# A change to a kernel

A Trainium2 kernel in Tile. Each change is traced through the code before it is run; then its result is given, and at the end why.

## The inputs

The reference program's inputs, by name, type and shape:

~~~text
L0_attn_x: float32 [8, 512, 128]
L0_attn_Wq: float32 [128, 128]
L0_attn_Wk: float32 [128, 128]
L0_attn_Wv: float32 [128, 1024]
L0_attn_Wo: float32 [1024, 128]
L0_ffn_w_gate: float32 [128, 8]
L0_ffn_c_fc: float32 [8, 128, 384]
L0_ffn_c_proj: float32 [8, 192, 128]
L1_attn_Wq: float32 [128, 128]
L1_attn_Wk: float32 [128, 128]
L1_attn_Wv: float32 [128, 128]
L1_attn_Wb: float32 [4, 128]
L1_attn_Wdec: float32 [4, 128]
L1_attn_Wmix: float32 [4, 128]
L1_attn_mix_bias: float32 [4]
L1_attn_wq_conv: float32 [128, 4]
L1_attn_wk_conv: float32 [128, 4]
L1_attn_wv_conv: float32 [128, 4]
L1_attn_onorm_w: float32 [32]
L1_attn_Wo: float32 [128, 128]
L1_ffn_wqkv: float32 [2, 128, 1536]
L1_ffn_q_scale: float32 [2, 64]
L1_ffn_k_scale: float32 [2, 64]
L1_ffn_wo: float32 [2, 512, 128]
L1_ffn_ln_g: float32 [2, 128]
L1_ffn_ln_b: float32 [2, 128]
L1_ffn_w1: float32 [2, 128, 682]
L1_ffn_b1: float32 [2, 682]
L1_ffn_w2: float32 [2, 341, 128]
L1_ffn_b2: float32 [2, 128]
~~~

## The kernel

This version passes the check below. Parts that the changes do not touch are left out, as marked.

~~~python
from contextlib import ExitStack
import numpy as np
import concourse.bass as bass
import concourse.tile as tile
from concourse import mybir
from concourse.masks import make_identity
F32 = mybir.dt.float32
F32R = mybir.dt.float32r
BF16 = mybir.dt.bfloat16
I32 = mybir.dt.int32
AF = mybir.ActivationFunctionType
ALU = mybir.AluOpType
AX = mybir.AxisListType
PSUM = bass.MemoryType.PSUM
DRAM = bass.MemoryType.DRAM
P = 128
B, T, D = 8, 512, 128
N = B * T
NT = N // P
TPB = T // P
NEG = -1.0e30
def bc(ap, axis, n):
    u = ap.unsqueeze(axis)
    shape = list(u.shape)
    shape[axis] = n
    return u.to_broadcast(shape)
def strided(ap, dims):
    return bass.AP(tensor=ap.tensor, offset=ap.offset, ap=[list(ap.ap[0])] + [list(d) for d in dims])
def token_rows(ap, b):
    return ap[b * T : (b + 1) * T, :].rearrange("(t p) d -> p t d", p=P)
class Consts:
    def __init__(self, nc, pool):
        self.ident = pool.tile([P, P], F32, name="ident")
        make_identity(nc, self.ident)
        self.ones = pool.tile([P, P], F32, name="ones")
        nc.vector.memset(self.ones, 1.0)
def rsqrt_bits(nc, pool, v, tag, bufs=2):
    n = v.shape[-1]
    y = pool.tile(list(v.shape), F32, name=f"rqy_{tag}", tag=f"rqy{n}", bufs=bufs)
    h = pool.tile(list(v.shape), F32, name=f"rqh_{tag}", tag=f"rqh{n}")
# ... lines 41 to 49 left out
def layernorm_tokens(nc, pool, src, dst, tiles, tag, on_act=False):
    n = len(tiles)
    st = pool.tile([P, n, nc.vector.BN_STATS_DIM], F32, name=f"lnst_{tag}", tag="lnst")
    mv = pool.tile([P, n, 2], F32, name=f"lnmv_{tag}", tag="lnmv")
# ... lines 54 to 56 left out
    rs = pool.tile([P, n], F32, name=f"lnrs_{tag}", tag="lnrs")
    nc.vector.tensor_scalar(rs, mv[:, :, 1], 1e-5, None, ALU.add)
    rs = rsqrt_bits(nc, pool, rs, tag)
    if on_act:
        nb = pool.tile([P, n], F32, name=f"lnnb_{tag}", tag="lnnb")
# ... lines 62 to 71 left out
def moe_logits(nc, psum, xnT, wg, lg, b):
    ps = psum.tile([P, 4, 8], F32, name=f"lg_ps{b}", tag="w")
    for k in range(4):
        t = 4 * b + k
        nc.tensor.matmul(ps[:, k, :], lhsT=xnT[:, t * P : (t + 1) * P], rhs=wg, start=True, stop=True)
    nc.scalar.copy(lg[:, 4 * b : 4 * b + 4, :], ps)
def data_dep(tc, ins, before, reason):
    tc.add_manual_dep(
        ins.ins, before.ins.name, mybir.DependencyInfo(mybir.DependencyClass.Sync, mybir.DependencyReason.DATA),
        reason=reason,
    )
def moe_route(nc, pool, lg, tmps, psum, cst):
    E, CAP = 8, 512
    tmps = [t.rearrange("p (k t e) -> p k t e", k=2, e=E) for t in tmps]
    mx = pool.tile([P, NT], F32, name="r_mx")
# ... lines 87 to 90 left out
    sm = pool.tile([P, NT], F32, name="r_sm")
# ... lines 92 to 98 left out
    nc.vector.tensor_tensor(key, lg, bc(mx, 2, E), ALU.subtract)
    nc.vector.tensor_scalar(tmp, p, float(np.finfo(np.float32).tiny), None, ALU.is_ge)
    nc.vector.tensor_tensor(key, key, tmp, ALU.mult)
    nc.vector.tensor_scalar(tmp, tmp, 1000.0, -1000.0, ALU.mult, ALU.add)
# ... lines 103 to 112 left out
    msk = tmps[2][:, 0]
    nc.vector.tensor_scalar(msk, rank, 2.0, None, ALU.is_lt)
    before = pool.tile([P, P], F32, name="before")
    nc.gpsimd.memset(before, 1.0)
# ... lines 117 to 120 left out
    both = psum.tile([P, 2, NT, E], F32, name="pre_ps", tag="w")
# ... lines 122 to 132 left out
    valid = cnt
    nc.vector.tensor_scalar(valid, pos, float(CAP), None, ALU.is_lt)
    nc.vector.tensor_tensor(p, p, valid, ALU.mult)
    base_i = pool.tile([P, E], I32, name="r_basei")
    nc.gpsimd.iota(base_i, [[CAP, E]], base=0, channel_multiplier=0)
    base = pool.tile([P, E], F32, name="r_base")
# ... lines 139 to 141 left out
    for k in range(2):
        nc.vector.tensor_scalar(msk, rank, float(k), None, ALU.is_equal)
        wk = pool.tile([P, NT], F32, name=f"r_w{k}")
        sl = pool.tile([P, NT], F32, name=f"r_slot{k}")
        vl = pool.tile([P, NT], F32, name=f"r_vl{k}")
# ... lines 147 to 149 left out
        off = pool.tile([P, NT], F32, name=f"r_off{k}")
        nc.vector.tensor_scalar(off, vl, -65536.0, 65536.0, ALU.mult, ALU.add)
        nc.vector.tensor_tensor(off, off, sl, ALU.add)
        si = pool.tile([P, NT], I32, name=f"r_si{k}")
        nc.vector.tensor_copy(si, off)
        nc.vector.tensor_tensor(sl, sl, vl, ALU.mult)
        gi = pool.tile([P, NT], I32, name=f"r_gi{k}")
# ... lines 157 to 161 left out
def moe_send(nc, tc, sidx, xn, tab, zeroed, sent, ts):
    for t in ts:
        for k in range(2):
            ins = nc.gpsimd.indirect_dma_start(
                out=tab[:],
                out_offset=bass.IndirectOffsetOnAxis(ap=sidx[k][:, t : t + 1], axis=0),
                in_=xn[:, t, :],
                in_offset=None,
                bounds_check=8 * 512 - 1,
                oob_is_err=False,
# ... lines 172 to 177 left out
def moe_experts(nc, tc, pool, psum, cst, tab, sent, tab2, c_fc, c_proj, experts):
    for e in experts:
        cfc = pool.tile([P, 384], F32, name=f"cfc{e}", tag="cfc")
        nc.sync.dma_start(out=cfc, in_=c_fc[e])
        cp0 = pool.tile([P, P], F32, name=f"cp0_{e}", tag="cp0")
        nc.sync.dma_start(out=cp0, in_=c_proj[e, 0:P, :])
        cp1 = pool.tile([64, P], F32, name=f"cp1_{e}", tag="cp1")
        nc.sync.dma_start(out=cp1, in_=c_proj[e, P:192, :])
        rows = slice(e * 512, (e + 1) * 512)
        xe = pool.tile([P, 4, P], F32, name=f"xe{e}", tag="xe")
# ... lines 188 to 190 left out
        tp = psum.tile([P, 4, P], F32, name=f"xe_ps{e}", tag="w")
        for t in range(4):
            tc.keep_in_program_order(nc.tensor.transpose(tp[:, t, :], xe[:, t, :], cst.ident))
        xeT = pool.tile([P, 512], F32, name=f"xeT{e}", tag="xeT")
        nc.scalar.copy(xeT, tp.rearrange("p t d -> p (t d)"))
        ms = []
        for c0, n in ((0, P), (P, 64)):
            aps = psum.tile([P, 512], F32, name=f"ea{e}_{c0}", tag="w")
            nc.tensor.matmul(aps[:n], lhsT=cfc[:, c0 : c0 + n], rhs=xeT, start=True, stop=True)
            sa = pool.tile([P, 512], F32, name=f"esa{e}_{c0}", tag="esa")
            nc.scalar.activation(sa[:n], aps[:n], AF.Silu)
            gps = psum.tile([P, 512], F32, name=f"eg{e}_{c0}", tag="w")
            nc.tensor.matmul(gps[:n], lhsT=cfc[:, 192 + c0 : 192 + c0 + n], rhs=xeT, start=True, stop=True)
            m = pool.tile([P, 512], F32, name=f"em{e}_{c0}", tag=f"em{c0}")
            nc.vector.tensor_tensor(m[:n], gps[:n], sa[:n], ALU.mult)
            ms.append(m)
        ops = psum.tile([P, 4, P], F32, name=f"eo{e}", tag="w")
# ... lines 208 to 211 left out
        oe = pool.tile([P, 4, P], F32, name=f"oe{e}", tag="xe")
        nc.vector.tensor_copy(oe, ops)
        nc.sync.dma_start(out=tab2[rows, :].rearrange("(t p) d -> p t d", p=P), in_=oe)
def moe_gather(nc, pool, tab2, gidx, q):
    g = pool.tile([P, 2, 4, P], F32, name=f"g{q}", tag="g")
    for t in range(4):
        for k in range(2):
            nc.gpsimd.indirect_dma_start(
                out=g[:, k, t, :],
                out_offset=None,
                in_=tab2[:],
                in_offset=bass.IndirectOffsetOnAxis(ap=gidx[k][:, 4 * q + t : 4 * q + t + 1], axis=0),
            )
    return g
def moe_combine(nc, tc, g, wts, gate, q):
    for t in range(4):
        T4 = 4 * q + t
        tc.keep_in_program_order(
            nc.vector.tensor_scalar(gate[:, T4, :], g[:, 0, t, :], wts[0][:, T4 : T4 + 1], None, ALU.mult)
        )
        nc.vector.scalar_tensor_tensor(
            gate[:, T4, :], g[:, 1, t, :], wts[1][:, T4 : T4 + 1], gate[:, T4, :], ALU.mult, ALU.add
        )
class Attn0:
    def __init__(self, nc, ctx, tc, cst, wpool, dram, zeros, ones, Wq, Wk, Wv, Wo):
        self.nc, self.tc, self.cst = nc, tc, cst
        self.wqk = wpool.tile([P, 2, P], F32, name="wqk0")
        nc.scalar.dma_start(out=self.wqk[:, 0, :], in_=Wq)
        nc.scalar.dma_start(out=self.wqk[:, 1, :], in_=Wk)
        self.wv = wpool.tile([P, 1024], F32, name="wv0")
        self.wo = wpool.tile([P, 8, P], F32, name="wo0")
        nc.scalar.dma_start(out=self.wv, in_=Wv)
        self.Wo, self.zeros, self.ones = Wo, zeros, ones
        self.mask = wpool.tile([P, 512], BF16, name="mask0")
# ... lines 246 to 255 left out
        maskT = wpool.tile([P, P], F32, name="maskT0")
# ... lines 257 to 266 left out
        self.maskT = wpool.tile([P, P], BF16, name="maskT0b")
        nc.vector.tensor_copy(self.maskT, maskT)
        self.identb = wpool.tile([P, P], BF16, name="ident0b")
        nc.vector.tensor_copy(self.identb, cst.ident)
        self.qk_d, self.m_d = [], []
        for n in range(2):
            m_d = dram.tile([2, 8, T], F32, name=f"m_d{n}")
            self.m_d.append(m_d)
            self.qk_d.append([])
            for m in range(2):
                self.qk_d[n].append(dram.tile([P, 4, T], F32, name=f"qk_d{n}_{m}"))
        self.constant_rows(0)
        self.r_d = [dram.tile([2, 4 * T], F32, name=f"r_d{n}") for n in range(4)]
        self.vp = ctx.enter_context(tc.tile_pool(name="a0v", bufs=2))
        self.qk = ctx.enter_context(tc.tile_pool(name="a0qk", bufs=2))
        self.sk = ctx.enter_context(tc.tile_pool(name="a0sk", bufs=2))
        self.pt = ctx.enter_context(tc.tile_pool(name="a0pt", bufs=2))
        self.cx = ctx.enter_context(tc.tile_pool(name="a0cx", bufs=1))
        self.sm = ctx.enter_context(tc.tile_pool(name="a0sm", bufs=4))
        self.psm = ctx.enter_context(tc.tile_pool(name="a0psm", bufs=2, space=PSUM))
        self.pss = ctx.enter_context(tc.tile_pool(name="a0pss", bufs=3, space=PSUM))
        self.psc = ctx.enter_context(tc.tile_pool(name="a0psc", bufs=2, space=PSUM))
    def constant_rows(self, n):
        for m in range(2):
            self.nc.sync.dma_start(out=self.qk_d[n][m][:, 3, :], in_=(self.zeros, self.ones)[m])
    def output_weights(self):
        for e in range(2):
            for G in range(2):
                self.nc.sync.dma_start(
                    out=self.wo[64 * e : 64 * e + 64, 4 * G : 4 * G + 4, :],
                    in_=self.Wo.rearrange("(G e i d) n -> G e d i n", G=2, e=2, i=4)[G, e],
                )
    def values(self, psum, xnT, b, hf):
        nc = self.nc
        vb = self.vp.tile([P, 4, 8, 65], F32, name=f"vb{b}_{hf}", tag="vb")
        nc.vector.memset(vb[:, :, :, 64:65], 1.0)
        for t in range(4):
            ps = psum.tile([P, 512], F32, name=f"v_ps{b}_{t}_{hf}", tag="w")
# ... lines 305 to 313 left out
    def stack(self, psum, xnT, b):
        nc = self.nc
        self.st = []
        for m in range(2):
            hl = self.qk.tile([P, 2, T], F32R, name=f"hl{b}_{m}", tag="hl")
            pool, tag = (self.pss, "s") if b == 0 else (psum, "w")
            ps = pool.tile([P, T], F32, name=f"qk_ps{b}_{m}", tag=tag)
# ... lines 321 to 327 left out
            s = self.sk.tile([P, 4, T], F32R, name=f"{'QK'[m]}S{b}", tag="QK"[m])
# ... lines 329 to 336 left out
    def maxima(self, b, g, st, mxs):
        nc = self.nc
        q, k = st
        for qb in range(4):
            w = (qb + 1) * P
            for i in range(4):
                rows = slice(32 * i, 32 * i + 32)
                pool, tag = (self.psm, "m")
                if b == 0 and g < 2:
                    pool, tag = ((self.psm, "m"), (self.pss, "s"), (self.psc, "c"), (self.pss, "s"))[i]
                s = pool.tile([P, 512], F32, name=f"s{b}_{g}_{qb}_{i}", tag=tag)
# ... lines 348 to 350 left out
                jk = self.sm.tile([P, 512], BF16, name=f"jk{b}_{g}_{qb}_{i}", tag="jk", bufs=2)
# ... lines 352 to 362 left out
    def place_maxima(self, psum, b, hf, st, mxs):
        nc, cst = self.nc, self.cst
        ps = psum.tile([8, T], F32, name=f"m_ps{b}_{hf}", tag="w")
        for qb in range(4):
            nc.tensor.transpose(ps[:, qb * P : (qb + 1) * P], mxs[:, qb, :], cst.ident)
        mh = self.qk.tile([8, 2, T], F32R, name=f"mh{b}_{hf}", tag="hl")
# ... lines 369 to 377 left out
    PTC = (0, 512, 1024, 896)
    @staticmethod
    def head(hp, e):
        return 8 * (hp // 4) + hp % 4 + 4 * e
    def probs(self, b, hp, st):
        nc = self.nc
        q, k = st
        pt = self.pt.tile([P, 2, 1280], F32, name=f"pt{b}_{hp}", tag="pt")
        sc = float(8.0**-0.5)
        def block(s, c0, e, j):
            h = self.head(hp, e)
            g, i = h // 4, h % 4
            rows = slice(32 * i, 32 * i + 32)
            w = 512 - j * P
            nc.tensor.matmul(
                s[:, c0 : c0 + w], lhsT=k[rows, g, j * P : (j + 1) * P], rhs=q[rows, g, j * P : T],
                start=True, stop=False,
            )
            nc.tensor.matmul(s[:, c0 : c0 + P], lhsT=self.identb, rhs=self.maskT, start=False, stop=True)
        for e in range(2):
            for n, js in enumerate(((0,), (1, 3))):
                s = self.pss.tile([P, 512], F32, name=f"st{b}_{hp}_{e}_{n}", tag="s")
# ... lines 400 to 402 left out
        s = self.pss.tile([P, 2, 256], F32, name=f"st{b}_{hp}_2", tag="s")
# ... lines 404 to 407 left out
    def weigh(self, b, hp, pt, vb, U):
        nc = self.nc
        for e in range(2):
            h = self.head(hp, e)
            c = self.psc.tile([65, T], F32, name=f"c{b}_{h}", tag="c")
# ... lines 413 to 422 left out
    def normalize(self, b, quad, U):
# ... lines 424 to 426 left out
        rc = self.sm.tile([P, 16], F32, name=f"rc{b}_{quad}", tag="rc")
# ... lines 428 to 430 left out
        R = self.cx.tile([64, 4, T], F32, name=f"R{b}_{quad}", tag="R")
        nc.sync.dma_start(out=R, in_=d[1:2, :].rearrange("o (e t) -> o e t", e=4).to_broadcast([64, 4, T]))
        ctxT = self.cx.tile([P, 2, T], F32, name=f"ctxT{b}_{quad}", tag="ctxT", bufs=4)
# ... lines 434 to 439 left out
    def project(self, psum, b, ctx):
        nc = self.nc
        sps = self.psc.tile([P, 4, P], F32, name=f"so_ps{b}", tag="c")
        for hp in range(8):
            for t in range(4):
                nc.tensor.matmul(
                    sps[:, t, :],
                    lhsT=ctx[hp // 2][:, hp % 2, t * P : (t + 1) * P],
                    rhs=self.wo[:, hp, :],
                    start=(hp == 0 and t == 0),
                    stop=(hp == 7 and t == 3),
                )
        s = self.cx.tile([P, 4, P], F32, name=f"s0_{b}", tag="s0", bufs=2)
        nc.vector.tensor_copy(s, sps)
        return s
    def run(self, psum, xnT, after, extra):
        steps = [(b, hp) for b in range(B) for hp in range(8)]
        sts, mx, vbs = {}, {}, {}
        def stack(b):
            sts[b] = self.stack(psum, xnT, b)
        def maxima(b, g):
            hf = g // 2
            if g % 2 == 0:
                mx[hf] = self.sm.tile([P, 4, 8], F32, name=f"mxs{b}_{hf}", tag="mxs", bufs=2)
            self.maxima(b, g, sts[b], mx[hf])
            if g % 2 == 1:
                self.place_maxima(psum, b, hf, sts[b], mx[hf])
        def values(b, hf):
            vbs[b, hf] = self.values(psum, xnT, b, hf)
# ... lines 469 to 482 left out
        for n, (b, hp) in enumerate(steps):
            cur = pt
            if n + 1 < len(steps):
                b1, hp1 = steps[n + 1]
                pt = self.probs(b1, hp1, sts[b1])
            if hp == 1 and b > 0:
                values(b, 1)
            if hp == 0 and b > 0:
                maxima(b, 3)
            if b + 1 < B:
# ... lines 493 to 498 left out
            if hp % 2 == 0:
                U = self.cx.tile([65, 4, T], F32, name=f"U{b}_{hp}", tag="U", bufs=2)
# ... lines 501 to 505 left out
            extra(n)
            if hp == 3 and b > 0:
                after(b - 1, self.project(psum, b - 1, old))
        after(B - 1, self.project(psum, B - 1, old))
def layer0(nc, tc, cst, a, xin, x1, dram, early):
    with ExitStack() as ctx, ExitStack() as done:
        big = ctx.enter_context(tc.tile_pool(name="l0big", bufs=1))
        psum = ctx.enter_context(tc.tile_pool(name="l0ps", bufs=1, space=PSUM))
        wp = ctx.enter_context(tc.tile_pool(name="l0w", bufs=1))
        xrp = ctx.enter_context(tc.tile_pool(name="l0x", bufs=2))
        rp = done.enter_context(tc.tile_pool(name="l0r", bufs=1, side="right"))
        lp = done.enter_context(tc.tile_pool(name="l0ln", bufs=1, side="right"))
        ep = done.enter_context(tc.tile_pool(name="l0e", bufs=1, side="right"))
        gp = done.enter_context(tc.tile_pool(name="l0g", bufs=2, side="right"))
        tp = done.enter_context(tc.tile_pool(name="l0t", bufs=1, side="right"))
        xn = big.tile([P, NT, D], F32, name="xn0")
        xnT = tp.tile([P, N], F32, name="xnT0")
        zero = ep.tile([P, 4, P], F32, name="zero", tag="xe")
        nc.vector.memset(zero, 0.0)
        ones = ep.tile([P, T], F32, name="one", tag="xeT")
        nc.vector.memset(ones, 1.0)
        tab = dram.tile([4096, D], F32, name="tab")
        tab2 = dram.tile([4096, D], F32, name="tab2")
# ... lines 529 to 533 left out
        wg = rp.tile([P, 8], F32, name="wg")
        lg = rp.tile([P, NT, 8], F32, name="lg")
        nc.sync.dma_start(out=wg, in_=a["L0_ffn_w_gate"])
        def normalized(q):
            layernorm_tokens(nc, lp, xn, xn, list(range(4 * q, 4 * q + 4)), f"a{q}", q > 0)
            ps = psum.tile([P, 4, P], F32, name=f"xnT_ps{q}", tag="w")
            for k in range(4):
                nc.tensor.transpose(ps[:, k, :], xn[:, 4 * q + k, :], cst.ident)
            nc.scalar.copy(xnT[:, q * 512 : (q + 1) * 512], ps.rearrange("p k d -> p (k d)"))
# ... lines 543 to 546 left out
        SEND, COMBINE = 8, 34
        EXPERTS = list(range(17, 33, 2))
        LATER = (COMBINE + 9 - 11 + 7) // 8
        def extra(n):
# ... lines 551 to 566 left out
            elif n < 8:
                moe_logits(nc, psum, xnT, wg, lg, n)
                if n == 7:
                    tmps = [ep.tile([P, T], F32, name=f"route_{g}", tag=g) for g in ("esa", "em0", "em128", "xeT")]
# ... lines 571 to 582 left out
            if n == COMBINE + 9:
# ... lines 584 to 586 left out
                for b in range(LATER):
                    s = at.cx.tile([P, 4, P], F32, name=f"s0_{b}r", tag="s0", bufs=2)
                    nc.gpsimd.dma_start(out=s, in_=token_rows(x1, b))
                    release(b, s)
            if n == 58:
                done.close()
                early(0, psum)
            elif 58 < n < 64:
                early(n - 58, psum)
        def release(b, s):
            xr = xrp.tile([P, 4, D], F32, name=f"xr{b}", tag="xr")
            nc.gpsimd.dma_start(out=xr, in_=token_rows(xin, b))
            nc.gpsimd.tensor_tensor(s, s, gate[:, 4 * b : 4 * b + 4, :], ALU.mult)
            nc.gpsimd.tensor_tensor(xr, xr, s, ALU.add)
            nc.gpsimd.dma_start(out=token_rows(x1, b), in_=xr)
        def after(b, s):
            if b < LATER:
                nc.sync.dma_start(out=token_rows(x1, b), in_=s)
            else:
                release(b, s)
        at.run(psum, xnT, after, extra)
class Delta:
    NB = 2
    NC = 16
    def __init__(self, nc, ctx, tc, cst, psum, xT_d, s1_d):
        self.nc, self.cst, self.psum, self.xT_d, self.s1_d = nc, cst, psum, xT_d, s1_d
        wp = ctx.enter_context(tc.tile_pool(name="dw", bufs=1, reuse_waits="tile"))
        self.gp = ctx.enter_context(tc.tile_pool(name="dg", bufs=1, reuse_waits="tile"))
        self.sp = ctx.enter_context(tc.tile_pool(name="dz", bufs=2, reuse_waits="tile"))
        self.px = ctx.enter_context(tc.tile_pool(name="dpx", bufs=1, reuse_waits="tile", space=PSUM))
        self.wp = wp
    def weights(self, a):
        nc, cst, psum, gp, wp = self.nc, self.cst, self.psum, self.gp, self.wp
        self.w = wp.tile([P, 3, P], F32, name="d_w")
        self.cw = wp.tile([P, 3, 4], F32, name="d_cw")
        wps = psum.tile([P, 4, P], F32, name="dw_ps", tag="d")
        for k, nm in enumerate("qkv"):
            nat = gp.tile([P, P], F32, name=f"d_nat{nm}", tag="d_nat", bufs=1)
# ... lines 625 to 627 left out
        nc.vector.tensor_copy(self.w, wps[:, 0:3, :])
        nc.vector.tensor_scalar(self.cw, self.cw, 0.5, None, ALU.mult)
        small = gp.tile([12, P], F32, name="d_small")
        for k, nm in enumerate(("Wb", "Wmix", "Wdec")):
            nc.sync.dma_start(out=small[4 * k : 4 * k + 4, :], in_=a[f"L1_attn_{nm}"])
        ps = psum.tile([P, 4, P], F32, name="dws_ps", tag="d")
        nc.tensor.transpose(ps[:, 0, 0:12], small, cst.ident[0:12, 0:12])
        self.wbm = wp.tile([P, 4, 32], F32, name="d_wbm")
        nc.vector.memset(self.wbm, 0.0)
        nc.vector.tensor_copy(self.wbm[:, :, 0:2], ps[:, 0, 0:8].rearrange("p (k h) -> p h k", k=2))
        self.wdec = wp.tile([P, 4, 32], F32, name="d_wdecT")
        nc.vector.tensor_copy(self.wdec, bc(ps[:, 0, 8:12], 2, 32))
        self.bias = wp.tile([P, 1], F32, name="d_bias")
        nc.vector.memset(self.bias, 0.0)
        for h in range(4):
            nc.sync.dma_start(out=self.bias[32 * h + 1 : 32 * h + 2, :], in_=a["L1_attn_mix_bias"][:, h : h + 1])
        nc.vector.tensor_scalar(self.bias, self.bias, 0.5, None, ALU.mult)
        nat = gp.tile([P, P], F32, name="d_nato", tag="d_nat", bufs=1)
        nc.sync.dma_start(out=nat, in_=a["L1_attn_Wo"])
        on = wp.tile([P, 1], F32, name="d_on")
        for h in range(4):
            nc.sync.dma_start(out=on[32 * h : 32 * h + 32, :], in_=a["L1_attn_onorm_w"])
        ps = psum.tile([P, 4, P], F32, name="dwo_ps", tag="d")
        nc.tensor.transpose(ps[:, 0, :], nat, cst.ident)
        self.wo = wp.tile([P, P], F32, name="d_wo")
        nc.vector.tensor_scalar(self.wo, ps[:, 0, :], on, 0.5, ALU.mult, ALU.mult)
        self.strict = wp.tile([P, 32], F32, name="d_strict")
        self.incl = wp.tile([P, 32], F32, name="d_incl")
# ... lines 656 to 667 left out
    def run(self):
        for g in range(B // self.NB):
            yield from self._prepare(g)
            yield from self._scan(g)
    def _prepare(self, g):
        nc, cst, gp, sp, psum = self.nc, self.cst, self.gp, self.sp, self.psum
        NB, NC = self.NB, self.NC
        def state(nm):
            return gp.tile([P, NB, T], F32, name=f"d_{nm}{g}", tag=f"d_{nm}")
        def scratch(nm, tag):
            return gp.tile([P, NB, T], F32, name=f"d_{nm}{g}", tag=f"d_s{tag}")
        def blocks(dst, src):
            nc.vector.transpose(dst, src)
        xp = gp.tile([P, NB, T], F32, name=f"d_xp{g}", tag="d_xp")
# ... lines 682 to 685 left out
        for m, dst in enumerate((qT, kraw, vT)):
            raw = scratch(f"raw{m}", 2 + m % 2)
            for bl in range(NB):
                ps = psum.tile([P, T], F32, name=f"d_pr{g}_{m}_{bl}", tag="d")
                nc.tensor.matmul(ps, lhsT=self.w[:, m, :], rhs=xp[:, bl, :], start=True, stop=True)
                nc.scalar.copy(raw[:, bl, :], ps)
            yield
            nc.gpsimd.tensor_scalar(dst, raw, self.cw[:, m, 3:4], None, ALU.mult)
            for j in range(1, 4):
                nc.vector.scalar_tensor_tensor(
# ... lines 696 to 706 left out
        ss = sp.tile([P, 2, NB * NC], F32, name=f"d_ss{g}", tag="ss")
        for m, src in enumerate((q_c, k_c)):
# ... lines 709 to 712 left out
            )
        nc.vector.tensor_scalar(ss, ss, 1e-6, None, ALU.add)
        self.rn = rsqrt_bits(nc, sp, ss, f"dn{g}")
        yield
        bmT, gam = scratch("bmT", 2), scratch("gam", 3)
        for bl in range(NB):
            for w, dst, bias in ((self.wbm, bmT, self.bias), (self.wdec, gam, 0.0)):
                ps = psum.tile([P, T], F32, name=f"d_gps{g}_{bl}", tag="d")
# ... lines 721 to 739 left out
        beta = sp.tile([P, NB * NC], F32, name=f"d_beta{g}", tag="beta")
        nc.vector.tensor_scalar(beta, bm[:, :, 0], 0.5, 0.5, ALU.mult, ALU.add)
        mix = sp.tile([P, NB * NC], F32, name=f"d_mix{g}", tag="mix")
        nc.vector.tensor_scalar(mix, bm[:, :, 1], 0.5, 0.5, ALU.mult, ALU.add)
        c1 = sp.tile([P, NB * NC], F32, name=f"d_c1{g}", tag="c1")
# ... lines 745 to 751 left out
        A = scratch("A", 0)
        for dst, rt, nm in ((A, kT, "A"), (A2T, qT, "A2")):
            for bl in range(NB):
                ps = psum.tile([P, NC, 32], F32, name=f"d_{nm}ps{g}_{bl}", tag="d")
# ... lines 756 to 793 left out
        Y = gp.tile([P, NB * NC, 16], F32, name=f"d_Y{g}", tag="d_s1T", bufs=1)
        yps = psum.tile([P, NB * NC, 16], F32, name=f"d_yps{g}", tag="d")
# ... lines 796 to 802 left out
        wps = psum.tile([P, NB * NC, 16], F32, name=f"d_wps{g}", tag="d")
# ... lines 804 to 812 left out
    def _scan(self, g):
        nc, cst, gp, sp, psum = self.nc, self.cst, self.gp, self.sp, self.psum
        NB, NC = self.NB, self.NC
        qT, kT, k_c, v_c, em_c, TT, A2T, mix, c1 = self.t
        hds = [slice(32 * h, 32 * h + 32) for h in range(4)]
        o = gp.tile([P, NB, NC, 32], F32, name=f"d_o{g}", tag="d_s0")
        S = sp.tile([P, NB, 32], F32, name=f"d_S{g}", tag="S")
        nc.vector.memset(S, 0.0)
        for c in range(NC):
            cols = slice(32 * c, 32 * c + 32)
            if c % 4 == 0:
                XO = self.px.tile([P, 8, NB, 32], F32, name=f"d_X{g}_{c}", tag="X")
                X, O = XO[:, 0:3], XO[:, 4:8]
            R = sp.tile([P, NB, 32], F32, name=f"d_R{g}_{c}", tag="R")
# ... lines 827 to 833 left out
            U = sp.tile([P, NB, 32], F32, name=f"d_U{g}_{c}", tag="U")
# ... lines 835 to 846 left out
            S1 = sp.tile([P, NB, 32], F32, name=f"d_S{g}_{c}", tag="S")
            nc.vector.tensor_tensor(S1, S, X[:, 2], ALU.add)
            S = S1
# ... lines 850 to 862 left out
        sq = gp.tile([P, NB * NC, 32], F32, name=f"d_osq{g}", tag="d_s3")
        nc.scalar.activation(sq, o3, AF.Square)
        ms = sp.tile([P, NB * NC], F32, name=f"d_ms{g}", tag="ms")
# ... lines 866 to 870 left out
        oT = gp.tile([P, NB, T], F32, name=f"d_oT{g}", tag="d_s1")
        nc.vector.transpose(oT.rearrange("p b t -> p (b t)"), o.rearrange("p b c d -> p (b c d)"))
        yield
        for bl in range(NB):
            ps = psum.tile([P, T], F32, name=f"d_wo{g}_{bl}", tag="d")
            nc.tensor.matmul(ps, lhsT=self.wo, rhs=oT[:, bl, :], start=True, stop=True)
            s = gp.tile([P, T], F32, name=f"d_s1{g}_{bl}", tag="d_s1T", bufs=1)
# ... lines 878 to 880 left out
HID = 341
HCH = ((0, P), (P, P), (2 * P, HID - 2 * P))
def rotary_tables():
    half = np.arange(0, 64, 2, dtype=np.float32)
    inv = np.float32(1.0) / np.float32(10000.0) ** (half / np.float32(64))
    t = np.arange(T, dtype=np.float32)
    fr = t[:, None] * inv[None, :]
    fr = np.concatenate([fr, fr], axis=-1).astype(np.float64)
    scale = ((half.astype(np.float64) + 25.6) / 89.6)[None, :] ** ((t - T // 2) / 32.0)[:, None].astype(np.float64)
    scale = np.concatenate([scale, scale], axis=-1)
    cos = np.cos(fr)
    sin = np.sin(fr)
    sin[:, 32:] *= -1.0
    return np.stack([cos * scale, sin * scale, cos / scale, sin / scale]).astype(np.float32)
class Ffn:
    def __init__(self, nc, ctx, tc, cst, a):
        self.nc, self.cst, self.a = nc, cst, a
        self.cp = ctx.enter_context(tc.tile_pool(name="fc", bufs=1, side="right"))
        self.wp = ctx.enter_context(tc.tile_pool(name="fw", bufs=1, side="right"))
        self.band = [self.cp.tile([P, P], F32, name=f"f_band{k}") for k in range(2)]
# ... lines 901 to 911 left out
        self.mean = self.cp.tile([P, P], F32, name="f_mean")
        nc.vector.memset(self.mean, 1.0 / D)
    def pools(self, ctx, tc, psum):
        self.psum = psum
        self.bp = ctx.enter_context(tc.tile_pool(name="fb", bufs=2, reuse_waits="tile"))
        self.tp = ctx.enter_context(tc.tile_pool(name="ft", bufs=2, reuse_waits="tile"))
        self.pss = ctx.enter_context(tc.tile_pool(name="fpss", bufs=1, reuse_waits="tile", space=PSUM))
    def attention_weights(self, l, lp, psum, tag, bufs=1):
        nc, a, wp, cst = self.nc, self.a, self.wp, self.cst
        if l == 0:
            self.wqkv = wp.tile([P, 2, 1536], F32R, name="f_wqkv")
            self.tab = wp.tile([P, 4, 4, 64], F32, name="f_tab")
        for m in range(3):
            c = slice(512 * m, 512 * m + 512)
            raw = lp.tile([P, T], F32, name=f"f_wraw{l}_{m}", tag="x1")
# ... lines 927 to 930 left out
        qk = wp.tile([1, P], F32, name=f"f_qkw{l}", tag=f"qk{l}")
        nc.sync.dma_start(out=qk[:, 0:64], in_=a["L1_ffn_q_scale"][l])
        nc.sync.dma_start(out=qk[:, 64:128], in_=a["L1_ffn_k_scale"][l])
        nc.vector.tensor_scalar(qk[:, 0:64], qk[:, 0:64], 8.0, None, ALU.mult)
        ps = psum.tile([P, P], F32, name=f"f_qkps{l}", tag=tag, bufs=bufs)
        nc.tensor.matmul(ps, lhsT=cst.ones[0:1, :], rhs=qk, start=True, stop=True)
# ... lines 937 to 939 left out
    def output_weights(self, l):
        self.wo = self.wp.tile([P, 4, P], F32, name=f"f_wo{l}", tag="wo")
        self.nc.sync.dma_start(out=self.wo, in_=self.a["L1_ffn_wo"][l].rearrange("(c p) d -> p c d", p=P))
    def forward_weights(self, l):
        nc, a, wp = self.nc, self.a, self.wp
        self.w1 = wp.tile([P, 2 * HID], F32, name=f"f_w1{l}", tag="w1")
        nc.sync.dma_start(out=self.w1, in_=a["L1_ffn_w1"][l])
        self.w2 = wp.tile([P, 3, P], F32, name=f"f_w2{l}", tag="w2")
        self.b1 = wp.tile([P, 6], F32, name=f"f_b1{l}", tag="b1")
        for k, (c0, n) in enumerate(HCH):
            nc.sync.dma_start(out=self.w2[0:n, k, :], in_=a["L1_ffn_w2"][l, c0 : c0 + n, :])
            for hf in range(2):
                c1 = hf * HID + c0
                nc.sync.dma_start(
                    out=self.b1[0:n, 3 * hf + k : 3 * hf + k + 1], in_=a["L1_ffn_b1"][l, c1 : c1 + n, :]
                )
        cols = wp.tile([P, 3], F32, name=f"f_cols{l}", tag="cols")
        for k, nm in enumerate(("ln_g", "ln_b", "b2")):
            nc.sync.dma_start(out=cols[:, k : k + 1], in_=a[f"L1_ffn_{nm}"][l])
        self.lg, lb, self.b2 = cols[:, 0:1], cols[:, 1:2], cols[:, 2:3]
        for hf in range(2):
            for k, (c0, n) in enumerate(HCH):
                c1 = hf * HID + c0
                col = slice(3 * hf + k, 3 * hf + k + 1)
                ps = self.psum.tile([P, 1], F32, name=f"f_b1ps{l}_{hf}_{k}", tag="v", bufs=3)
                nc.tensor.matmul(ps[0:n, :], lhsT=self.w1[:, c1 : c1 + n], rhs=lb, start=True, stop=True)
                nc.vector.tensor_tensor(self.b1[0:n, col], self.b1[0:n, col], ps[0:n, :], ALU.add)
    def add_residual(self, y, b, cols, ps, bias=None):
        nc = self.nc
        for rows, c in ((slice(0, 64), 0), (slice(64, 128), 1)):
            d = y[rows, b, cols.start + c : cols.stop + c]
            if bias is None:
                nc.vector.tensor_tensor(d, ps[rows, :], d, ALU.add)
            else:
                nc.vector.scalar_tensor_tensor(d, ps[rows, :], bias[rows, :], d, ALU.add, ALU.add)
    def project(self, y, l, b, t):
        nc = self.nc
        u = f"{l}_{b}_{t}"
        if t == 0:
            self.yh = self.bp.tile([P, T], F32R, name=f"f_yh{u}", tag="yh")
            self.yl = self.bp.tile([P, T], F32R, name=f"f_yl{u}", tag="yl")
            nc.scalar.copy(self.yh, y[:, b, 0:T])
            nc.gpsimd.tensor_tensor(self.yl, y[:, b, 0:T], self.yh, ALU.subtract)
            self.vlast = self.kTlast = None
        cols = slice(t * P, (t + 1) * P)
        tab = self.tab.rearrange("p (m s) t d -> p m s t d", s=2)
        parts = ((self.yh[:, cols], 0), (self.yl[:, cols], 0), (self.yh[:, cols], 1))
        qk = self.bp.tile([P, 2, 8, 64], F32, name=f"f_qk{u}", tag="qk", bufs=3)
        rs = self.bp.tile([P, 2, 8, 64], F32, name=f"f_rs{u}", tag="rs", bufs=2)
        sq = self.bp.tile([P, 16, 64], F32, name=f"f_sq{u}", tag="sq", bufs=1)
        for m in range(2):
            ps = self.psum.tile([P, 8, 64], F32, name=f"f_p{u}_{m}", tag="q", bufs=2)
# ... lines 992 to 999 left out
        ps = self.psum.tile([P, 512], F32, name=f"f_pv{u}", tag="q", bufs=2)
        for k, (lt, wi) in enumerate(parts):
            nc.tensor.matmul(ps, lhsT=lt, rhs=self.wqkv[:, wi, 1024:1536], start=(k == 0), stop=(k == 2))
        v = self.bp.tile([P, 512], F32, name=f"f_v{u}", tag="v", bufs=4)
        nc.scalar.copy(v, ps)
        v2 = self.bp.tile([P, 512], F32, name=f"f_v2{u}", tag="v2", bufs=3)
        if self.vlast is None:
            nc.gpsimd.memset(v2[0:64, :], 0.0)
        else:
            nc.sync.dma_start(out=v2[0:64, :], in_=self.vlast[64:128, :])
        nc.sync.dma_start(out=v2[64:128, :], in_=v[0:64, :])
        self.vlast = v
        ss = self.tp.tile([P, 16], F32, name=f"f_ss{u}", tag="ss")
        nc.vector.tensor_reduce(ss, sq, AX.X, ALU.add)
        nc.vector.tensor_scalar(ss, ss, 1e-24, None, ALU.max)
        rn = rsqrt_bits(nc, self.tp, ss, f"f{u}", 3)
        d3, r3 = qk.rearrange("p m h d -> p (m h) d"), rs.rearrange("p m h d -> p (m h) d")
        for k in range(2):
            d, e = slice(32 * k, 32 * k + 32), slice(32 - 32 * k, 64 - 32 * k)
            nc.gpsimd.tensor_tensor(d3[:, :, d], d3[:, :, d], r3[:, :, e], ALU.add)
        nc.gpsimd.tensor_tensor(d3, d3, bc(rn, 2, 64), ALU.mult)
        return qk, v2, v
    def scores(self, u, t, qk):
        nc, cst = self.nc, self.cst
        kT = self.bp.tile([P, 4, 192], F32, name=f"f_kT{u}", tag="kT", bufs=2)
        if t == 0:
            nc.gpsimd.memset(kT[:, :, 0:64], 0.0)
        else:
            nc.vector.tensor_copy(kT[:, :, 0:64], self.kTlast[:, :, 128:192])
        self.kTlast = kT
        qT = self.bp.tile([P, 4, P], F32, name=f"f_qT{u}", tag="qT", bufs=2)
        for m, dst in ((1, kT[:, :, 64:192]), (0, qT)):
            ps = self.pss.tile([P, 4, P], F32, name=f"f_tp{u}_{m}", tag="s")
            src = qk[:, m].rearrange("p h d -> p (h d)")
            for c in range(4):
                nc.tensor.transpose(ps[:, c, :], src[:, c * P : (c + 1) * P], cst.ident)
            nc.scalar.copy(dst, ps)
        pr = self.bp.tile([P, 8, P], F32, name=f"f_pr{u}", tag="pr", bufs=3)
        mx = self.tp.tile([P, 8], F32, name=f"f_mx{u}", tag="mx", bufs=3)
        sm = self.tp.tile([P, 8], F32, name=f"f_sm{u}", tag="sm", bufs=3)
        band = self.band[1 if t == 0 else 0]
        for s in range(2):
            sps = self.pss.tile([P, 4, P], F32, name=f"f_s{u}_{s}", tag="s")
            rows = slice(64 * s, 64 * s + 64)
            for c in range(4):
                for w in range(2):
                    nc.tensor.matmul(
                        sps[64 * w : 64 * w + 64, c, :],
                        lhsT=qT[rows, c, 64 * w : 64 * w + 64],
                        rhs=kT[rows, c, 64 * w : 64 * w + P],
                        start=True,
                        stop=True,
                    )
            for c in range(4):
                hh = 4 * s + c
                nc.vector.tensor_tensor_reduce(
                    pr[:, hh, :], sps[:, c, :], band, -1.0, 3.0e38, ALU.add, ALU.min, accum_out=mx[:, hh : hh + 1]
                )
        for hh in range(8):
            col = slice(hh, hh + 1)
            nc.scalar.activation(pr[:, hh, :], pr[:, hh, :], AF.Exp, bias=mx[:, col], scale=-1.0, accum_out=sm[:, col])
        nc.vector.reciprocal(sm, sm)
        nc.gpsimd.tensor_tensor(pr, pr, bc(sm, 2, P), ALU.mult)
        return pr
    def values(self, u, y, b, t, v2, v, pr):
        nc, cst = self.nc, self.cst
        pts = []
        for s in range(2):
            ps = self.psum.tile([P, 4, P], F32, name=f"f_ptp{u}_{s}", tag="v", bufs=3)
            for c in range(4):
                nc.tensor.transpose(ps[:, c, :], pr[:, 4 * s + c, :], cst.ident)
            pt = self.bp.tile([P, 4, P], F32, name=f"f_pt{u}_{s}", tag="pt", bufs=3)
            nc.scalar.copy(pt, ps)
            pts.append(pt)
        ops = self.psum.tile([P, 4, P], F32, name=f"f_o{u}", tag="v", bufs=3)
        for s in range(2):
            for c in range(4):
                hd = 2 * c + s
                for w in range(2):
                    q = slice(64 * w, 64 * w + 64)
                    nc.tensor.matmul(
                        ops[64 * s : 64 * s + 64, c, q],
                        lhsT=(v2, v)[w][:, 64 * hd : 64 * hd + 64],
                        rhs=pts[s][:, c, q],
                        start=True,
                        stop=True,
                    )
        oT = self.bp.tile([P, 4, P], F32, name=f"f_oT{u}", tag="oT", bufs=2)
        nc.scalar.copy(oT, ops)
        ps = self.psum.tile([P, P], F32, name=f"f_wops{u}", tag="v", bufs=3)
        for c in range(4):
            nc.tensor.matmul(ps, lhsT=self.wo[:, c, :], rhs=oT[:, c, :], start=(c == 0), stop=(c == 3))
        self.add_residual(y, b, slice(t * P, t * P + P), ps)
    def feed_forward(self, y, l, b):
        nc, cst, psum = self.nc, self.cst, self.psum
        h = y[:, b, 0:T]
        def work(nm, tag="ff"):
            return self.bp.tile([P, T], F32, name=f"f_{nm}{l}_{b}", tag=tag, bufs=(3 if tag == "ff" else 1))
        mps = psum.tile([P, T], F32, name=f"f_mps{l}_{b}", tag="v", bufs=3)
        nc.tensor.matmul(mps, lhsT=self.mean, rhs=h, start=True, stop=True)
        hc = work("hc", "hc")
        nc.vector.tensor_tensor(hc, h, mps, ALU.subtract)
        sq = work("hsq")
        nc.scalar.activation(sq, hc, AF.Square)
        vps = psum.tile([P, 4], F32, name=f"f_var{l}_{b}", tag="v", bufs=3)
        for t in range(4):
            nc.tensor.matmul(
                vps[:, t : t + 1], lhsT=sq[:, t * P : (t + 1) * P], rhs=self.mean[:, 0:1], start=True, stop=True
            )
        rs = self.tp.tile([P, 4], F32, name=f"f_rstd{l}_{b}", tag="rstd")
        nc.vector.tensor_scalar(rs, vps, 1e-5, None, ALU.add)
        rs = rsqrt_bits(nc, self.tp, rs, f"fv{l}_{b}")
        rps = psum.tile([P, T], F32, name=f"f_rps{l}_{b}", tag="v", bufs=3)
        for t in range(4):
            nc.tensor.matmul(
                rps[:, t * P : (t + 1) * P],
                lhsT=rs[:, t : t + 1].to_broadcast([P, P]),
                rhs=cst.ident,
                start=True,
                stop=True,
            )
        hn = work("hn", "hn")
        nc.vector.scalar_tensor_tensor(hn, hc, self.lg, rps, ALU.mult, ALU.mult)
        ms = []
        for k, (c0, n) in enumerate(HCH):
            gps = psum.tile([P, T], F32, name=f"f_g{l}_{b}_{k}", tag="v", bufs=3)
            nc.tensor.matmul(gps[0:n], lhsT=self.w1[:, HID + c0 : HID + c0 + n], rhs=hn, start=True, stop=True)
            gl = work(f"gl{k}", "gl")
            nc.scalar.activation(gl[0:n], gps[0:n], AF.Gelu, bias=self.b1[0:n, 3 + k : 4 + k])
            aps = psum.tile([P, T], F32, name=f"f_a{l}_{b}_{k}", tag="v", bufs=3)
            nc.tensor.matmul(aps[0:n], lhsT=self.w1[:, c0 : c0 + n], rhs=hn, start=True, stop=True)
            m = work(f"m{k}")
            nc.vector.scalar_tensor_tensor(m[0:n], aps[0:n], self.b1[0:n, k : k + 1], gl[0:n], ALU.add, ALU.mult)
            ms.append(m)
        ps = psum.tile([P, T], F32, name=f"f_w2ps{l}_{b}", tag="v", bufs=3)
        for k, (c0, n) in enumerate(HCH):
            nc.tensor.matmul(ps, lhsT=self.w2[0:n, k, :], rhs=ms[k][0:n], start=(k == 0), stop=(k == 2))
        self.add_residual(y, b, slice(0, T), ps, self.b2)
class Layer1:
    def __init__(self, nc, tc, ctx, cst, a, x1, out, dram):
        self.nc, self.tc, self.ctx, self.cst, self.a, self.x1, self.out = nc, tc, ctx, cst, a, x1, out
        self.xT_d = dram.tile([B, P, T], F32, name="xT_d")
        self.s1_d = dram.tile([B, P, T], F32, name="s1_d")
    def early(self, k, psum):
        nc, tc, ctx = self.nc, self.tc, self.ctx
        if k == 0:
            yp = ctx.enter_context(tc.tile_pool(name="resid", bufs=1, side="right"))
            self.lp = ctx.enter_context(tc.tile_pool(name="t1", bufs=2, side="right"))
            self.f = Ffn(nc, ctx, tc, self.cst, self.a)
            self.y = yp.tile([P, B, T + 1], F32, name="y")
            nc.gpsimd.memset(self.y[64:128, :, 0:1], 0.0)
            nc.gpsimd.memset(self.y[0:64, :, T : T + 1], 0.0)
            self.start(0, psum, "w")
            self.f.attention_weights(0, self.lp, psum, "w")
        elif k < 5:
            self.start(k, psum, "w")
    def start(self, b, psum, tag):
        nc, y = self.nc, self.y
        x = self.lp.tile([P, 4, D], F32, name=f"x1_{b}", tag="x1")
        nc.sync.dma_start(out=x, in_=token_rows(self.x1, b))
        layernorm_tokens(nc, self.lp, x, x, list(range(4)), f"b{b}")
        ps = psum.tile([P, 4, P], F32, name=f"xp_ps{b}", tag=tag)
        for t in range(4):
            nc.tensor.transpose(ps[:, t, :], x[:, t, :], self.cst.ident)
        xt = self.lp.tile([P, T], F32, name=f"xt{b}", tag="xt", bufs=1)
        nc.scalar.copy(xt, ps.rearrange("p t d -> p (t d)"))
        nc.sync.dma_start(out=self.xT_d[b], in_=xt)
        nc.vector.tensor_copy(y[0:64, b, 0:T], xt[0:64, :])
        nc.gpsimd.tensor_copy(y[64:128, b, 1 : T + 1], xt[64:128, :])
    def finish(self, b, psum):
        nc, y = self.nc, self.y
        g = self.lp.tile([P, T + 1], F32, name=f"fin_g{b}", tag="x1")
        nc.scalar.activation(g, y[:, b, :], AF.Tanh, scale=0.5)
        nc.vector.scalar_tensor_tensor(g, g, 1.0, y[:, b, :], ALU.add, ALU.mult)
        s = self.lp.tile([P, T], F32, name=f"fin_s{b}", tag="xt", bufs=1)
        nc.sync.dma_start(out=s, in_=self.s1_d[b])
        for rows, c in ((slice(0, 64), 0), (slice(64, 128), 1)):
            nc.gpsimd.tensor_tensor(s[rows, :], s[rows, :], g[rows, c : c + T], ALU.mult)
        ps = psum.tile([P, 4, P], F32, name=f"fin_ps{b}", tag="d")
        for t in range(4):
            nc.tensor.transpose(ps[:, t, :], s[:, t * P : (t + 1) * P], self.cst.ident)
        o = self.lp.tile([P, 4, P], F32, name=f"fin_o{b}", tag="x1")
        nc.sync.dma_start(out=o, in_=token_rows(self.x1, b))
        nc.vector.tensor_tensor(o, o, ps, ALU.add)
        nc.sync.dma_start(out=token_rows(self.out, b), in_=o)
    def run(self):
        with ExitStack() as ctx:
            self.batches(ctx)
    def batches(self, ctx):
        nc, tc, f, y = self.nc, self.tc, self.f, self.y
        psum = ctx.enter_context(tc.tile_pool(name="l1ps", bufs=1, reuse_waits="tile", space=PSUM))
        f.pools(ctx, tc, psum)
        dl = Delta(nc, ctx, tc, self.cst, psum, self.xT_d, self.s1_d)
        pieces = dl.run()
        dl.weights(self.a)
        f.forward_weights(0)
        total, done, n = 4 * 43, 0, 0
        for l in range(2):
            for b in range(B):
                if b == 0:
                    f.output_weights(l)
                if l == 1 and b == 0:
                    f.attention_weights(1, self.lp, psum, "q", 2)
                if l == 0 and b + 5 < B:
                    self.start(b + 5, psum, "d")
                for t in range(4):
                    n += 1
                    while done * 2 * B * 4 * 10 < (n - 2) * total * 11 and done < total:
                        done += 1
                        next(pieces, None)
                    u = f"{l}_{b}_{t}"
                    qk, v2, v = f.project(y, l, b, t)
                    pr = f.scores(u, t, qk)
                    f.values(u, y, b, t, v2, v, pr)
                if l == 1 and b == 0:
                    f.forward_weights(1)
                f.feed_forward(y, l, b)
                if l == 1:
                    if b == B - 1:
                        for _ in pieces:
                            pass
                    self.finish(b, psum)
def network(tc, out, a):
    nc = tc.nc
    with ExitStack() as ctx:
        cp = ctx.enter_context(tc.tile_pool(name="const", bufs=1))
        dram = ctx.enter_context(tc.tile_pool(name="dram", bufs=1, space=DRAM))
        xin = a["L0_attn_x"].rearrange("b t d -> (b t) d")
        x1 = dram.tile([N, D], F32, name="x1")
        cst = Consts(nc, cp)
        l1 = Layer1(nc, tc, ctx, cst, a, x1, out.rearrange("b t d -> (b t) d"), dram)
        layer0(nc, tc, cst, a, xin, x1, dram, l1.early)
        with tc.block(name="layer1", schedule_with_timeline_sim=True):
            l1.run()
_INS = [
    "L0_attn_x",
    "L0_attn_Wq",
    "L0_attn_Wk",
    "L0_attn_Wv",
    "L0_attn_Wo",
    "L0_ffn_w_gate",
    "L0_ffn_c_fc",
    "L0_ffn_c_proj",
    "L1_attn_Wq",
    "L1_attn_Wk",
    "L1_attn_Wv",
    "L1_attn_Wb",
    "L1_attn_Wdec",
    "L1_attn_Wmix",
    "L1_attn_mix_bias",
    "L1_attn_wq_conv",
    "L1_attn_wk_conv",
    "L1_attn_wv_conv",
    "L1_attn_onorm_w",
    "L1_attn_Wo",
    "L1_ffn_wqkv",
    "L1_ffn_q_scale",
    "L1_ffn_k_scale",
    "L1_ffn_wo",
    "L1_ffn_ln_g",
    "L1_ffn_ln_b",
    "L1_ffn_w1",
    "L1_ffn_b1",
    "L1_ffn_w2",
    "L1_ffn_b2",
]
_COLUMNS = {
    "L1_attn_onorm_w": (32, 1),
    "L1_attn_mix_bias": (1, 4),
    "L1_ffn_q_scale": (2, 1, 64),
    "L1_ffn_k_scale": (2, 1, 64),
    "L1_ffn_ln_g": (2, D, 1),
    "L1_ffn_ln_b": (2, D, 1),
    "L1_ffn_b1": (2, 2 * HID, 1),
    "L1_ffn_b2": (2, D, 1),
}
def kernel(**inputs):
    import concourse.bacc as bacc
    from concourse.bass_utils import run_bass_kernel_spmd
    nc = bacc.Bacc("TRN2", target_bir_lowering=False, num_devices=1)
    data = {}
    for name in _INS:
        v = np.ascontiguousarray(inputs[name])
        data[name] = v.reshape(_COLUMNS[name]) if name in _COLUMNS else v
    data["rotary"] = rotary_tables()
    arrays, aps = {}, {}
    for name, v in data.items():
        arrays[f"in_{name}_dram"] = v
        aps[name] = nc.dram_tensor(f"in_{name}_dram", v.shape, mybir.dt.from_np(v.dtype), kind="ExternalInput").ap()
    out = nc.dram_tensor("out_0_dram", (B, T, D), F32, kind="ExternalOutput").ap()
    with tile.TileContext(nc) as tc:
        network(tc, out, aps)
    r = run_bass_kernel_spmd(nc, [arrays], core_ids=[0])
    return r.results[0]["out_0_dram"]
~~~

## The check

Each version is built for the chip and then run in the instruction-level simulator with its race detector on. The run must end, and the outputs must be finite and agree with the reference within bounds. A version can fail by a data race, a semaphore race, a deadlock, NaN or inf, wrong values, a read of memory that it has not written, or a refusal by the build. The simulator fills memory that was never written with NaN and refuses most reads of bytes that still belong to an earlier tile. Tile gives a tile its slot at its first write; tiles of one tag take their slots in the order in which the code first writes them, while other ready work may be reordered; a deadlock over slots is found when the kernel is built. The race detector takes semaphore waits and drains, with what follows from them, as order. Queue order serves between TensorE's matmuls and transposes, except in the row-tile case below; on another engine it does not order a compute instruction's write after an earlier compute instruction's read, whatever the distance. It also counts as data races, when nothing orders them, two engines on one PSUM bank and 32-partition quadrant, reads included; two matmuls from different row tiles of one tiling mode into one bank and quadrant; and two Pool instructions in which different Q7 cores both read or both write the same 16 partitions, the cores being counted from each operand's start partition. A wait on an engine's compute instruction covers its earlier compute instructions. Most reads of SBUF or PSUM bytes last written under another tensor's name are refused, padding included.

## Change 1, to the kernel above

~~~diff
--- before.py
+++ after.py
@@ -1204,7 +1204,7 @@
                     self.start(b + 5, psum, "d")
                 for t in range(4):
                     n += 1
-                    while done * 2 * B * 4 * 10 < (n - 2) * total * 11 and done < total:
+                    while done * 2 * B * 4 * 20 < (n - 1) * total * 20 and done < total:
                         done += 1
                         next(pieces, None)
                     u = f"{l}_{b}_{t}"
~~~

### Trace

1. One hunk, in `Layer1.batches`. The pacing condition changes from `done * 2 * B * 4 * 10 < (n - 2) * total * 11` to `done * 2 * B * 4 * 20 < (n - 1) * total * 20`. No shape, tag or operand changes. What moves is the place in program order where pieces of `dl.run()` are emitted relative to `start`, `project`, `scores`, `values`, `feed_forward` and `finish`. Buffers reached through that order are the DRAM tiles `xT_d` and `s1_d`, PSUM tag "d", and the d_* slots.

2. Numbers: `total` = 4 * 43 = 172 and 2 * B * 4 = 64. The old loop leaves the smallest `done` that is at least 2.956 * (n - 2). The new one leaves the smallest that is at least 2.6875 * (n - 1). Both are capped at 172.
   - n = 1: old 0, new 0.
   - n = 2: old 0, new 3.
   - n = 12: old 30, new 30.
   - n = 36: old 101, new 95.
   - n = 60: old 58 * 2.956 = 171.46, so 172. New 59 * 2.6875 = 158.56, so 159.
   - n = 64: old 172, new 63 * 2.6875 = 169.3, so 170.

3. Do early pieces now run before their inputs exist? `_prepare(0)` needs batches 0 and 1 of `xT_d`. `early` calls `start` for k = 0 to 4 in layer 0, and `dl.weights(self.a)` stands before the loop. Group 1 (batches 2 and 3) begins near piece 43, at n = 17, also covered. Group 2 needs batch 5, written by `self.start(b + 5, psum, "d")` at b = 0. Group 3 begins near piece 129, at n = 49, while batch 7 is started at b = 2, n = 9. The input side is ordered.

4. Output side: `finish(b)` runs in the l = 1 pass after the four t trips, at n = 32 + 4 * (b + 1), and reads `nc.sync.dma_start(out=s, in_=self.s1_d[b])`. The writer is the tail of `_scan(g)`, after `oT`, a `yield` and the `d_wo` matmuls into `ps` for each `bl`. The store itself lies in left-out lines 878 to 880, but `s1_d` is handed to `Delta` and no printed line writes it, so its values can only come from there. Group g covers batches 2g and 2g + 1.

5. With 43 pieces per group, as `total = 4 * 43` states, group g ends around piece 43 * (g + 1).
   - finish(0), n = 36: 95 pieces emitted, group 0 needs 43.
   - finish(2), n = 44: 43 * 2.6875 = 115.6, so 116; group 1 needs 86.
   - finish(4), n = 52: 51 * 2.6875 = 137.06, so 138; group 2 needs 129.
   - finish(6), n = 60: 159 emitted, group 3 needs about 172. It is 13 pieces short.

6. Does the drain close this? `for _ in pieces: pass` stands under `if b == B - 1`, so it runs only before finish(7). At b = 6 it does not run. finish(6) is emitted with group 3 still inside its scan loop, before `oT` exists for that group.

7. Could the real yield count be much below 43? Many yields are in left-out lines (_prepare, _scan), so the count cannot be confirmed by hand. Group 3 would have to be complete after 159 resumptions, about 39 or 40 per group. The old formula reaches exactly 172 at n = 60, the very trip before finish(6), which agrees with 43 being the actual count and that deadline being the intended one.

8. What does the early read meet? Tile derives dependencies from accesses in traced order, so the load of `s1_d[6]` gets no wait on a store traced afterwards; the later store is ordered behind the load instead. `s1_d` is one tile with batches 0 to 5 already written, while the slice for batch 6 never was. The load therefore takes unwritten DRAM, which the simulator fills with NaN. The next consumers are `nc.gpsimd.tensor_tensor(s[rows, :], s[rows, :], g[rows, c : c + T], ALU.mult)` and the transposes into `fin_ps6`.

9. Slots: PSUM tag "d" is shared by `start`, `finish` and the pieces, and its interleaving shifts. Whether a "d" tile is live across a yield depends partly on left-out lines. The printed users are each evacuated soon after, and finishes 0 to 5 fell amid pieces before as well. No new cycle is shown.

10. Weighing: the read of `s1_d[6]` before its producer is traced holds on every schedule if the piece count is near 43. A NaN result would be its consequence. A slot deadlock is only a remote possibility. The forecast is a failure by reading DRAM that was never written.

Verdict before the run: it reads memory that it has not written, or goes out of bounds (chance of passing: 8 in 100).

### Result

The version produced NaN or inf.

~~~text
NonfiniteError: s1_d_69 has 65536 nan elements, 100%
~~~

## Trying a fix

Steps 5, 6 and 8 found this. The message's 65536 elements are P * T = 128 * 512, one batch slice of `s1_d`, and 100% fits `s1_d[6]` never stored. The drain must precede `finish(6)`, the last group's first reader; moving it keeps the new pacing.

~~~diff
--- before.py
+++ after.py
@@ -1216,5 +1216,5 @@
                 f.feed_forward(y, l, b)
                 if l == 1:
-                    if b == B - 1:
+                    if b == B - Delta.NB:
                         for _ in pieces:
                             pass
~~~

`B - Delta.NB` is 6, so group 3 is exhausted, its stores traced, before `finish(6)` loads `s1_d[6]`; `finish(7)` follows as well. Later `next(pieces, None)` calls return None harmlessly. About 13 pieces now come in one run after `feed_forward`, which shifts the sharing of tag "d". A slot deadlock or a race that the NaN hid remains possible, but the pieces keep their own order, so passing is likely. Chance of passing: 88 in 100.

The patched version passed the check.

The pass confirms that batch 6 was read too early: moving the drain alters nothing before earlier finishes, and batch 7 was already drained. This cures the fault and keeps the new pace through n = 60, though it was not run on a chip. The store into `s1_d` is in no printed line, so the fix rests on the generator making it, which the pass bears out. It gives up spreading the last pieces over trips 61 to 64. `finish(0)`, `finish(2)` and `finish(4)` still rely on the pace alone, with 95, 116 and 138 pieces.

## Why change 1 failed

The rule is one of traced order: a producer must be emitted before its reader, since Tile orders a store after an earlier-traced load and does not make that load wait for the later-traced store. Before the change the pace itself met the deadline: 58 * 2.95625 = 171.46 gave 172 pieces at n = 60. A chip would meet the same fault (not run): the load would take whatever that DRAM held, and nothing would make the output right.

The trace in hindsight. Steps 5 and 6 decided it, and the counts 95, 116, 138, 159 and 170 hold on recounting. Step 8 predicted the NaN fill; the verdict named the unwritten read, which is the same event. Step 6's "still inside its scan loop" and step 7's 43 yields per group rested on left-out lines. The runs settle that 159 pieces were too few for batch 6, and the kernel before the change shows that 172 suffice there. The patched version exhausts the generator, so it does not fix the exact count. The slot doubt in step 9 did not arise: the failing build and run got as far as the NaN report, and the patched version passed.

To carry over. When a change alters how fast a generator of producer code is advanced, compute its count at each consumer, especially the last one before any final drain, and compare it with the count that consumer's data needs.
